# A change to a kernel

A Trainium2 kernel in raw Bass. Each change is traced through the code before it is run; then its result is given, and at the end why.

## The inputs

From the reference program:

~~~python
kernel_name = 'mk_adaln_ffn_d2_seqx_r4_a27a66'
~~~

The reference program's inputs, by name, type and shape:

~~~text
x: float32 [32, 64, 1024]
cond_128: float32 [32, 128]
fside_S_0: float32 [64]
L0_cond_weight: float32 [64, 16, 9]
L0_cond_c_weight: float32 [64, 128]
L0_ffn_w_up_codes: int32 [2818048]
L0_ffn_w_up_absmax: float32 [44032]
L0_ffn_b_up: float32 [2752]
L0_ffn_w_up_lora_a: float32 [1024, 16]
L0_ffn_w_up_lora_b: float32 [16, 2752]
L0_ffn_w_down_codes: int32 [2818048]
L0_ffn_w_down_absmax: float32 [44032]
L0_ffn_b_down: float32 [1024]
L0_ffn_w_down_lora_a: float32 [2752, 16]
L0_ffn_w_down_lora_b: float32 [16, 1024]
L1_cond_W0: float32 [128, 128]
L1_cond_b0: float32 [128]
L1_cond_W1: float32 [128, 128]
L1_cond_b1: float32 [128]
L1_cond_W2: float32 [128, 8]
L1_cond_b2: float32 [8]
L1_cond_weight: float32 [8, 64, 64, 1]
L1_cond_bias_k: float32 [8, 64]
L1_ffn_gate_w: float32 [8, 1024]
L1_ffn_gate_b: float32 [8]
L1_ffn_expert_w: float32 [8, 1024, 1024]
L1_ffn_expert_b: float32 [8, 1024]
~~~

## The kernel

This version passes the check below. Parts that the changes do not touch are left out, as marked.

~~~python
from contextlib import ExitStack
import concourse.bass as bass
import numpy as np
from concourse import mybir
F32 = mybir.dt.float32
F32R = mybir.dt.float32r
BF16 = mybir.dt.bfloat16
I32 = mybir.dt.int32
U32 = mybir.dt.uint32
ALU = mybir.AluOpType
ACT = mybir.ActivationFunctionType
AX = mybir.AxisListType
P = 128
B, CH, L = 32, 64, 1024
GROUPS, TAPS = 4, 9
GC = CH // GROUPS
J = P // GC
MB = L // J + 1
# ... lines 19 to 22 left out
CHUNK = 512
NC = N // CHUNK
CB = CHUNK // CH
JOBS = NC * UNITS
WT = 4 * UNITS
KT = L // P
R = 16
RS = 32
RK = 3 * RS
E = 8
# ... lines 33 to 39 stand in the diff
NS = (N + E * (ST - 1)) // ST
NSP = NS + 1
SC = NS * ST // P
ONEHOT = 5
EMPTY = 1 << 20
NF4 = np.array([-1.0, -0.6961928009986877, -0.5250730514526367, -0.39491748809814453, -0.28444138169288635,
                -0.18477343022823334, -0.09105003625154495, 0.0, 0.07958029955625534, 0.16093020141124725,
                0.24611230194568634, 0.33791524171829224, 0.44070982933044434, 0.5626170039176941,
                0.7229568362236023, 1.0], np.float32)
def nf4_terms():
    f, terms = NF4.astype(np.float64), []
# ... lines 51 to 61 left out
def wait(eng, sem, value):
    if isinstance(value, int) and value <= 0:
        return
    eng.wait_ge(sem, value)
# ... lines 66 to 71 left out
def program(nc, x_nat, x_conv, toep, cond_t, ctx_w_t, chan_bias, codes_up, codes_dn, am_up, am_dn, bias_up,
            lora_tab, lora_up_b, lora_dn_at, bias_dn, w0, b0, w1, b1, w2, b2, kern, kern_b, gate_t, gate_b, gate_pick,
            exp_w, exp_b, out):
    TERMS = nf4_terms()
    NCH = len(TERMS) - 1
    ctx = ExitStack()
    with ctx:
        def sem(name):
            return ctx.enter_context(nc.semaphore(name))
        def sb(stack, name, shape, dt=F32):
            return stack.enter_context(nc.sbuf_tensor(name, shape, dt))
# ... lines 83 to 87 left out
        ones = sb(ctx, "ones", [P, P])
# ... lines 89 to 94 left out
        conv = ExitStack()
# ... lines 96 to 110 left out
        low = ExitStack()
        wl = sb(low, "wl", [P, 2, 4, L], F32R)
        low.close()
        sb(conv, "even_whole", [P, 4, L])
        stage0 = sb(conv, "stage0", [P, KT, 2, CHUNK], F32R)
        conv.close()
        sb(conv, "even_whole_too", [P, 4, L])
        tz1 = sb(conv, "tz1", [P, 2, GROUPS, P])
        ctxd1 = sb(conv, "ctxd1", [P, B - LATE, CH], F32R)
        late_xcv = [sb(conv, f"late_xcv{i}", [P, 2, GROUPS, MB]) for i in range(1, 4)]
        conv.close()
        tail = ExitStack()
        sb(tail, "last_low", [P, 4, L])
        kerns = sb(tail, "kerns", [E, CH * CH])
# ... lines 125 to 130 stand in the diff
        dyn = ExitStack()
        z32 = sb(dyn, "z32", [P, 2, L])
        bdg = sb(dyn, "bdg", [P, TILES, P])
        gts = sb(dyn, "gts", [P, KT, GQ])
        zt = sb(dyn, "zt", [P, L])
        lt = sb(dyn, "lt", [P, 2, P])
        dyn.close()
        term = sb(late, "term", [P, 2, L])
        codes = sb(late, "codes", [P, 2, L], I32)
# ... lines 140 to 160 left out
        xcv = ((xcv0, *early_xcv), (xcv0, *late_xcv))
        tz, ctxd = (tz0, tz1), (ctxd0, ctxd1)
        stages = (stage0, stage1, stage2, ring)
# ... lines 164 to 174 left out
        before = sb(moe, "before", [P, E, E])
# ... lines 176 to 205 left out
        through = sb(moe, "through", [P, E], I32)
# ... lines 207 to 211 left out
        pair = [ctx.enter_context(nc.psum_tensor(f"pair{i}", [P, 1024], F32)) for i in range(4)]
        bank = [pair[i // 2][:, i % 2 * 512:(i % 2 + 1) * 512] for i in range(8)]
        ident_ready, ones_ready = sem("ident_ready"), sem("ones_ready")
        mlp_const, kerns_in, ffn_const = sem("mlp_const"), sem("kerns_in"), sem("ffn_const")
        mlp_mm, mlp_act, mlp_dve, att_ready = sem("mlp_mm"), sem("mlp_act"), sem("mlp_dve"), sem("att_ready")
        agg_mm, agg_ready, aggs_stored, bdg_zero = sem("agg_mm"), sem("agg_ready"), sem("aggs_stored"), sem("bdg_zero")
        aggb_mm, aggb_ready = sem("aggb_mm"), sem("aggb_ready")
        ctx_const, ctx_mm, ctx_split, mask_ready, ctxd_ready, tz_in = (sem(n) for n in (
            "ctx_const", "ctx_mm", "ctx_split", "mask_ready", "ctxd_ready", "tz_in"))
        xcv_in = [sem(f"xcv_in{i}") for i in range(4)]
        conv_mm, x1h_ready, x1l_ready = sem("conv_mm"), sem("x1h_ready"), sem("x1l_ready")
        x1_stored = [sem(f"x1_stored{i}") for i in range(NC)]
        acc_in = [sem(f"acc_in{i}") for i in range(NC)]
        codes_in = [sem(f"codes_in{i}") for i in range(2)]
# ... lines 226 to 231 stand in the diff
        x1_used = sem("x1_used")
        up_mm, relu_done, hh_ready, hl_ready = sem("up_mm"), sem("relu_done"), sem("hh_ready"), sem("hl_ready")
        dn_mm, acc_added = sem("dn_mm"), sem("acc_added")
        bdg_in = sem("bdg_in")
        bdn_in, bias_added = sem("bdn_in"), sem("bias_added")
        z_mm, z_ready, z_tr, zt_ready, gate_mm, lt_ready, pick_mm, logit_ready = (sem(n) for n in (
            "z_mm", "z_ready", "z_tr", "zt_ready", "gate_mm", "lt_ready", "pick_mm", "logit_ready"))
        gts_in, digits_ready = sem("gts_in"), sem("digits_ready")
        z_stored = [sem(f"z_stored{i}") for i in range(2)]
        x_stored = [sem(f"x_stored{i}") for i in range(2)]
        iotas, route_const, route_dve, route_mm, row_ready, slot_mm, table_ready, tiles_ready = (sem(n) for n in (
            "iotas", "route_const", "route_dve", "route_mm", "row_ready", "slot_mm", "table_ready", "tiles_ready"))
        zidx_ready, xidx_ready = sem("zidx_ready"), sem("xidx_ready")
        zg_in = [sem(f"zg_in{i}") for i in range(4)]
        xg_in = [sem(f"xg_in{i}") for i in range(4)]
        xb_in = [sem(f"xb_in{i}") for i in range(4)]
        wraw_in = [[sem(f"wraw_in{b}{i}") for i in range(KT)] for b in range(2)]
        whr_ready, wlr_ready, chunk_mm = sem("whr_ready"), sem("wlr_ready"), sem("chunk_mm")
# ... lines 250 to 255 stand in the diff
            return wh[:, 1 - n // 4 % 2, n % 4]
        def low_part(n):
            return wl[:, n // 4 % 2, n % 4]
        block = ctx.enter_context(nc.Block())
        MLP_CONSTS = 9
        @block.sync
        def _(sp):
            for dst, src in ((ct[:], cond_t), (cwt[:], ctx_w_t), (cbias[:], chan_bias)):
                sp.dma_start(dst, src).then_inc(ctx_const, 16)
            sp.dma_start(tz0[:], toep).then_inc(tz_in, 16)
            def load_pair(p):
# ... lines 267 to 273 stand in the diff
            def load_lora(i, n):
                wait(sp, lora_ready, i * 8 + n)
                src = lora_up_b if n % 4 < 2 else lora_dn_at
                sp.dma_start(lora_raw[:], src[bass.ds(i * 4 + 2 * (n // 4) + n % 2, 1)].rearrange(
                    "a r n -> (a r) n")).then_inc(lora_in, 16)
            def load_scales(i, n):
                t = i * 4 + 2 * (n // 4) + n % 2
                wait(sp, scaled, i * 8 + n)
                if n % 4 < 2:
                    sp.dma_start(am[:, 0:P].rearrange("p (o n) -> p o n", o=1), am_up[bass.ds(t, 1)].rearrange(
                        "a k (o n) -> (a k) o n", o=1).broadcast_to([16, 8, P])).then_inc(am_in, 16)
                else:
                    sp.dma_start(am[:], am_dn[bass.ds(t, 1)].broadcast_to([64, 2, L])).then_inc(am_in, 16)
            def load_x1(i, q):
                if isinstance(i, int) and i == 0 and q < 2 * NC:
                    sp.wait_ge(x1_stored[q % NC], 16 * KT)
                    sp.wait_ge(x1_stored[NC - 1], 16 * KT)
                for kt in range(KT):
                    if kt < KT - 1:
                        sp.wait_ge(x1_used, i * (8 * (KT - 1)) + (KT - 1) * (q - 1) + kt + 1)
                    else:
                        sp.wait_ge(up_mm, i * 8 + q)
                    sp.dma_start(ring[:, kt].rearrange("p s t -> p (s t)").bitcast(F32),
                                 x1_dram[q % NC, kt]).then_inc(x1_in[kt], 16)
# ... lines 298 to 321 stand in the diff
            sp.wait_ge(up_mm, 1)
            sp.wait_ge(x1_stored[0], 16 * KT)
            sp.dma_start(tz1[:], toep).then_inc(tz_in, 16)
            for p in range(LATE // 2, B // 2):
                load_pair(p)
            load_codes(0, 4)
            load_lora(0, 4)
            for i in rounds(sp, UNITS // 2, last=True):
                for k in range(8):
                    if not isinstance(i, int) or i == 0 or k < 7:
                        load_codes(i, k + 5)
                    load_scales(i, k + 4)
                    if not isinstance(i, int) or i == 0 or k < 7:
# ... lines 335 to 337 left out
            sp.wait_ge(scaled, WT)
            sp.wait_ge(ab_mm, WT)
            for dst, src in ((cta[:], cond_t), (w0s[:], w0), (b0s[:], b0), (w1s[:], w1), (b1s[:], b1), (w2s[:], w2),
                             (b2s[:], b2), (kernb[:], kern_b), (gbs[:], gate_b)):
                sp.dma_start(dst, src).then_inc(mlp_const, 16)
            sp.dma_start(bdn[:], bias_dn.broadcast_to([P, L])).then_inc(bdn_in, 16)
            sp.wait_ge(dn_mm, TILES * (UNITS - 1))
            sp.dma_start(kerns[:], kern).then_inc(kerns_in, 16)
            load_x1(UNITS // 2, 2)
            load_x1(UNITS // 2, 3)
            def store_rows(c):
                for t in range(CT * c, CT * (c + 1)):
                    sp.wait_ge(acc_added, TILES * (UNITS - 1) + t + 1)
                    sp.dma_start(x_dram[t * P:(t + 1) * P], acc[:, t]).then_inc(x_stored[t % 2], 16)
            sp.dma_start(pick[:], gate_pick).then_inc(gts_in, 16)
            sp.wait_ge(bdg_zero, 1)
            sp.dma_start(gts[:], gate_t).then_inc(gts_in, 16)
# ... lines 355 to 358 left out
            def load_expert(e):
                for kt in range(KT):
                    if e > 1:
                        sp.wait_ge(wraw_in[e % 2][kt], 16 * (e // 2 + e % 2))
                    else:
                        sp.wait_ge(z_ready, KT * e + kt + 1)
                    sp.dma_start(wraw[:, e % 2, kt], exp_w[e, :, kt]).then_inc(wraw_in[e % 2][kt], 16)
            for kt in range(KT):
                sp.sem_inc(wraw_in[1][kt], 16)
            load_expert(0)
            load_expert(1)
            sp.wait_ge(tiles_ready, TABLES)
            for e in range(2, E):
                done = sp.value_load(through[0:1, e - 1:e], min_val=1, max_val=NS * KT + 1)
                sp.wait_ge(wlr_ready, done)
                load_expert(e)
        @block.gpsimd
        def _(pool):
            last_row = pool.to_reg(N - 1)
            nc.gpsimd.memset(ident[:], 0.0).then_inc(ident_ready, 1)
            nc.gpsimd.memset(ones[:], 1.0).then_inc(ones_ready, 1)
            pool.wait_ge(ident_ready, 1)
            nc.gpsimd.affine_select(out=ident[:], in_=ident[:], compare_op=ALU.not_equal, fill=1.0, base=0,
                                    pattern=[[-1, P]], channel_multiplier=1).then_inc(ident_ready, 1)
# ... lines 383 to 400 stand in the diff
                store_x1(3, kt)
            with pool.Fori(1, UNITS // 2) as i:
                for c in range(NC):
                    pool.wait_ge(acc_added, i * 32 + 4 * (c + 1))
                    pool.dma_start(acc[:, bass.ds(i + (CT * c - 1), 1)].rearrange("p a l -> p (a l)"),
                                   x_nat[bass.ds(i * P + (CT * c - 1) * P, P)], accum_op=ALU.add).then_inc(acc_in[c], 16)
            pool.wait_ge(term_ready, NCH * WT)
            nc.gpsimd.memset(bdg[:], 0.0).then_inc(bdg_zero, 1)
            pool.wait_ge(agg_ready, 2)
            for c in range(4):
                pool.dma_start(bd_dram.rearrange("b i o -> b (i o)").rearrange("b (g c n) -> c b g n", g=2, c=4)[c],
                               aggs[c * B:(c + 1) * B].rearrange("b (g n) -> b g n", g=2)).then_inc(aggs_stored, 16)
# ... lines 413 to 424 left out
            for i in rounds(pool, TILES // 2):
                for k in range(2):
                    wait(pool, z_ready, i * 2 + k + 1)
# ... lines 428 to 432 left out
            def gather_z(i, s):
                wait(pool, tr_mm, i * 4 + s - 3)
                pool.sem_inc(pool_passed, 1)
                rows = zidx[:, s % 4:s % 4 + 1]
                if isinstance(i, int) and 4 * i + s < 3:
                    rows = table[:, s:s + 1]
# ... lines 439 to 487 left out
        def _(act):
# ... lines 489 to 491 left out
            nc.scalar.activation(ctxp[:], bank[3][:, 0:CH], ACT.Copy).then_inc(ctx_split, 1)
            def perceptron(step):
                if step == 0:
                    act.wait_ge(mlp_mm, 1)
                    nc.scalar.activation(hid1[:], bank[2][:, 0:B], ACT.Gelu, bias=b0s[:, 0:1]).then_inc(mlp_act, 1)
                elif step == 1:
                    act.wait_ge(mlp_mm, 2)
                    nc.scalar.activation(hid2[:], bank[3][:, 0:B], ACT.Gelu, bias=b1s[:, 0:1]).then_inc(mlp_act, 1)
# ... lines 500 to 503 left out
            def aggregated(g):
                act.wait_ge(agg_mm, g + 1)
                nc.scalar.activation(aggs[:, g * 512:(g + 1) * 512], bank[2 + g], ACT.Copy).then_inc(agg_ready, 1)
            def look(out, n, m):
                sign, scale, bend = TERMS[m]
                return nc.scalar.activation(out, codes[:, n % 2], ACT.Relu, scale=scale, bias=-scale * bend)
            def head(i, n):
                act.wait_ge(codes_in[n % 2], i * 64 + 16 * (n // 2 + 1))
                unit = n // 4 - 2
                if isinstance(i, int) and i == 0 and n == 4:
                    act.wait_ge(conv_mm, B)
                if n % 4 < 2:
                    wait(act, up_mm, i * 8 + 4 * unit + 4)
                else:
                    wait(act, dn_mm, i * 32 + 4 * (4 * unit + 4))
                look(whole(n), n, 0).then_inc(head_ready, 1)
            def ramps(i, n, terms):
                for m in terms:
# ... lines 522 to 527 stand in the diff
                nc.scalar.activation(lora_t[:, n % 2], lora_raw[:], ACT.Copy).then_inc(lora_high_ready, 1)
            def high(i, n):
                act.wait_ge(w_ready, i * 8 + n + 1 + (n >= 4 and n % 4 == 0))
                nc.scalar.activation(high_part(n), whole(n), ACT.Copy).then_inc(wh_ready, 1)
            def relu(i, q):
                act.wait_ge(up_mm, i * 8 + q + 1)
                act.sem_inc(act_passed, 1)
                for s in range(2):
                    nc.scalar.activation(bank[s], bank[s], ACT.Relu,
                                         bias=bup[:, bass.ds(i * 4 + 2 * (q // 4) + s, 1)]).then_inc(relu_done, 1)
                wait(act, dn_mm, i * 32 + 4 * (q - 1))
# ... lines 539 to 589 stand in the diff
                    if not early and k % 4 in (0, 3):
                        high(i, k + 3)
                    lora_high(i, k + 4)
                    if k % 4 == 2:
                        ramps(i, k + 4, (3, 4))
                        high(i, k + 2)
                        high(i, k + 3)
                        ramps(i, k + 4, (5, 6))
                    else:
                        head(i, k + 4)
                        ramps(i, k + 4, range(1, 7))
                    if not early:
                        relu(i, k + 1)
# ... lines 603 to 616 left out
            def z_bias(i, p):
                act.wait_ge(z_mm, i * 2 + p + 1)
                wait(act, z_stored[p % 2], i * 16 + 16 * (p // 2))
# ... lines 620 to 652 left out
        def _(dve):
            def perceptron(step):
# ... lines 655 to 669 left out
                else:
                    dve.wait_ge(aggb_mm, 1)
                    for c in range(2):
                        rows = slice(64 * c, 64 * c + 64)
# ... lines 674 to 676 left out
            nc.vector.tensor_tensor(mask[:], ident[:, 0:B], ident[:, B:2 * B], ALU.add).then_inc(mask_ready, 1)
            dve.wait_ge(ctx_split, 1)
            nc.vector.tensor_tensor(ctxp[B:2 * B], bank[3][B:2 * B, 0:CH], ctxp[B:2 * B], ALU.subtract).then_inc(ctx_split, 1)
            dve.wait_ge(ctx_split, 2)
            dve.wait_ge(mask_ready, 1)
            def context(first, last):
                dst, at = (ctxd[0], first) if first < LATE else (ctxd[1], first - LATE)
                n = last - first
                nc.vector.tensor_tensor(dst[:, at:at + n], ctxp[:].rearrange("p (b o) -> p b o", b=1).broadcast_to([P, n, CH]),
                                        mask[:, first:last].rearrange("p (b o) -> p b o", o=1).broadcast_to([P, n, CH]),
                                        ALU.mult).then_inc(ctxd_ready, 1)
            context(0, CB)
            context(CB, LATE)
            def add_ramps(i, n, terms):
                for m in terms:
                    e = NCH * n + m - 1
                    dve.wait_ge(term_ready, i * (8 * NCH) + e + 1)
                    if m == 1:
                        dve.wait_ge(head_ready, i * 8 + n + 1)
                    else:
                        dve.wait_ge(term_added, i * (8 * NCH) + e)
                    op = ALU.add if TERMS[m][0] > 0 else ALU.subtract
# ... lines 699 to 705 stand in the diff
                else:
                    tile, by = whole(n), am[:]
                nc.vector.tensor_tensor(tile, tile, by, ALU.mult).then_inc(scaled, 1)
            def add_lora(i, n):
                if n >= 4 and n % 4 < 2:
# ... lines 711 to 715 left out
                nc.vector.tensor_tensor(whole(n), whole(n), pair[1][:], ALU.add).then_inc(w_ready, 1)
            def add_half(i, n, h):
# ... lines 718 to 720 left out
                nc.vector.tensor_tensor(both, both, pair[1][:].rearrange("p (c s n) -> p s c n", c=4, n=P),
                                        ALU.add).then_inc(w_ready, 1)
            def lora_low(i, n):
                dve.wait_ge(lora_high_ready, i * 8 + n + 1)
                nc.vector.tensor_tensor(lora_t[2 * RS:RK, n % 2], lora_raw[2 * RS:RK], lora_t[2 * RS:RK, n % 2],
                                        ALU.subtract).then_inc(lora_ready, 1)
            def low(i, n):
                dve.wait_ge(wh_ready, i * 8 + n + 1)
                nc.vector.tensor_tensor(low_part(n), whole(n), high_part(n), ALU.subtract).then_inc(wl_ready, 1)
            def hidden_low(i, q):
                dve.wait_ge(hh_ready, i * 8 + q + 1)
                h = 2 * (q % 2)
                nc.vector.tensor_tensor(hl[:, h:h + 2], pair[0][:].rearrange("p (s t) -> p s t", s=2), hh[:, h:h + 2],
                                        ALU.subtract).then_inc(hl_ready, 1)
            def add_down(i, q, j):
                dve.wait_ge(dn_mm, i * 32 + 4 * q + j + 1)
                a = acc[:, CT * (q % NC) + j]
                if isinstance(i, int) and i == 0 and q < NC:
                    dve.wait_ge(up_mm, 2 + q // 2)
                    dve.wait_ge(x1_stored[1 + q // 2], 16 * KT)
                    nc.vector.tensor_copy(a, pair[2 + j % 2][:]).then_inc(acc_added, 1)
                    return
                if j == 0 and q >= NC and not isinstance(i, int):
                    dve.wait_ge(acc_in[q - NC], i * 16)
                dve.wait_ge(acc_added, i * 32 + 4 * (q - NC) + j + 1)
# ... lines 746 to 805 stand in the diff
                        add_ramps(i, k + 4, (1,))
                        lora_low(i, k + 4)
                        add_ramps(i, k + 4, (2,))
                        add_down(i, k, 0)
                        add_ramps(i, k + 4, (3, 4))
                        add_down(i, k, 1)
                        add_ramps(i, k + 4, (5, 6, 7))
                    else:
                        if k % 4 != 2:
                            add_ramps(i, k + 4, (1,))
                        if k % 4 in (0, 3):
                            low(i, k + 3)
                        lora_low(i, k + 4)
# ... lines 819 to 986 left out
        def _(pe):
            mm = nc.tensor.matmul
# ... lines 989 to 996 left out
            mm(bank[3][:, 0:CH], ones[0:1, :], cbias[:], start=False, stop=True).then_inc(ctx_mm, 1)
            def perceptron(step):
                if step == 0:
                    pe.wait_ge(mlp_const, 16 * MLP_CONSTS)
                    pe.wait_ge(w_ready, WT)
                    mm(bank[2][:, 0:B], w0s[:], cta[:, 0:B], start=True, stop=True).then_inc(mlp_mm, 1)
                elif step == 1:
                    pe.wait_ge(mlp_act, 1)
                    mm(bank[3][:, 0:B], w1s[:], hid1[:], start=True, stop=True).then_inc(mlp_mm, 1)
                elif step == 2:
                    pe.wait_ge(mlp_act, 2)
                    mm(bank[3][0:B, 0:E], hid2[:], w2s[:], start=True, stop=False)
                    mm(bank[3][0:B, 0:E], ones[0:1, 0:B], b2s[:], start=False, stop=True).then_inc(mlp_mm, 1)
                elif step == 3:
                    pe.wait_ge(mlp_dve, 4)
                    nc.tensor.transpose(bank[2][0:E, 0:B], satt[:, E:2 * E], ident[0:B, 0:B]).then_inc(mlp_mm, 1)
                else:
                    pe.wait_ge(att_ready, 1)
                    mm(bank[3][:, 0:B], kernb[:], att_t[:], start=True, stop=True).then_inc(aggb_mm, 1)
            def aggregate(g):
                pe.wait_ge(aggb_ready, 2)
                pe.wait_ge(kerns_in, 16)
                for c in range(4):
# ... lines 1020 to 1042 stand in the diff
                wait(pe, w_ready, i * 8 + n - 1 + h)
                for c in range(4):
                    ins = mm(pair[1][:, c * 2 * P:(c + 1) * 2 * P], lora[:, (4 * h + c) * P:(4 * h + c + 1) * P],
                             lora_t[:].rearrange("p s n -> p (s n)"), start=True, stop=True)
                ins.then_inc(ab_mm, 1)
            def lora_product(i, n):
# ... lines 1049 to 1053 left out
                wait(pe, w_ready, i * 8 + n)
                for h in range(2):
                    if n % 4 < 2:
                        for c in range(4):
                            ins = mm(bank[2 + h][:, c * P:(c + 1) * P], lora[:, (4 * h + c) * P:(4 * h + c + 1) * P],
                                     lora_t[:, n % 2], start=True, stop=True)
                    else:
                        ins = mm(bank[2 + h], lora_t[:, n % 2], lora[:, h * 512:(h + 1) * 512], start=True, stop=True)
                ins.then_inc(ab_mm, 1)
            def up(i, q, between=None, halves=None):
                pe.wait_ge(wl_ready, i * 8 + 4 * (q // 4) + 2)
                wait(pe, hl_ready, i * 8 + q)
                for kt in range(KT):
                    if isinstance(i, int) and i == 0 and q < NC:
                        parts = stages[q]
                        if kt == 0:
                            pe.wait_ge(x1l_ready, CB * (q + 1))
                    else:
                        parts = ring
                        pe.wait_ge(x1_in[kt], i * 128 + 16 * (q - NC + 1))
                    for s in range(2):
                        c = slice(kt * P, (kt + 1) * P)
                        n = 4 * (q // 4) + s
                        ins = three(bank[s], high_part(n)[:, c], low_part(n)[:, c], parts[:, kt, 0], parts[:, kt, 1],
# ... lines 1078 to 1085 left out
            def down(i, q, between=None):
# ... lines 1087 to 1089 left out
                for j in range(CT):
                    wait(pe, acc_added, i * 32 + 4 * q + j - 1)
                    c = slice(j * P, (j + 1) * P)
                    for dh in range(2):
                        d = slice(dh * 512, (dh + 1) * 512)
                        for s in range(2):
                            n = 4 * (q // 4) + 2 + s
                            ins = three(bank[4 + 2 * (j % 2) + dh], hh[:, 2 * hp + s, c], hl[:, 2 * hp + s, c],
                                        high_part(n)[:, d], low_part(n)[:, d], s == 0, s == 1)
                    ins.then_inc(dn_mm, 1)
                    if j == 1 and between:
                        lora_product(*between)
            def last_whole(sums, c, hp, last):
                for dh in range(2):
                    d = slice(dh * 512, (dh + 1) * 512)
                    ins = three(sums[dh], hh[:, 2 * hp, c], hl[:, 2 * hp, c], high_part(2)[:, d], low_part(2)[:, d],
                                not last, last)
                return ins
            def last_halves(sums, c, hp, last):
                for k, (a, b) in enumerate(((hh, high_part(3)), (hh, low_part(3)), (hl, high_part(3)))):
                    for dh in range(2):
                        rows, d = slice(dh * 64, (dh + 1) * 64), slice(dh * 512, (dh + 1) * 512)
                        ins = mm(sums[dh], a[rows, 2 * hp + 1, c], b[rows, d], start=k == 0 and not last, stop=k == 2 and last)
                return ins
            def last_down(q):
# ... lines 1115 to 1117 left out
                for j in range(CT):
                    wait(pe, acc_added, i * 32 + 4 * q + j - 1)
                    c = slice(j * P, (j + 1) * P)
                    sums = [bank[4 + 2 * (j % 2) + dh] for dh in range(2)]
                    for k in (j % 2, 1 - j % 2):
                        ins = last_halves(sums, c, hp, k != j % 2) if k else last_whole(sums, c, hp, k != j % 2)
# ... lines 1124 to 1145 stand in the diff
                    down(i, k, (i, k + 4))
            for k in range(NC):
                if k < NC - 1:
                    up(UNITS // 2, k + 1).then_inc(up_mm, 1)
                    perceptron(2 * k)
                last_down(k)
                if k < 2:
                    perceptron(2 * k + 1)
            def z_product(i, p):
                wait(pe, z_ready, i * 2 + p - 1)
                for h in range(2):
                    rows = acc[:, i * 2 + p, h * 512:(h + 1) * 512]
                    ins = mm(bank[4 * (p % 2) + h], bdg[:, i * 2 + p], rows,
                             start=True, stop=True)
                ins.then_inc(z_mm, 1)
            def z_transposed(i, p):
                pe.wait_ge(z_ready, i * 2 + p + 1)
                wait(pe, zt_ready, i * 2 + p)
                for kt in range(KT):
                    ins = nc.tensor.transpose(pair[1][:, kt * P:(kt + 1) * P], z32[:, p % 2, kt * P:(kt + 1) * P], ident[:])
                ins.then_inc(z_tr, 1)
            def gate(i, p):
                pe.wait_ge(zt_ready, i * 2 + p + 1)
                wait(pe, lt_ready, i * 2 + p - 1)
                for kt in range(KT):
                    ins = mm(bank[6 + p][kt % 4 * GQ:(kt % 4 + 1) * GQ, 0:P], gts[:, kt], zt[:, kt * P:(kt + 1) * P],
                             start=kt < 4, stop=kt >= 4)
                ins.then_inc(gate_mm, 1)
# ... lines 1174 to 1203 left out
            for j in range(1, TILES):
                ins = mm(bank[0][:, j * E:P], ones_b[:], oh[:, 0:TILES - j].rearrange("p t e -> p (t e)"),
# ... lines 1206 to 1211 left out
            for t in range(TILES):
                pe.wait_ge(row_ready, t + 1)
                ins = mm(bank[3][:, 0:2 * SC], atrow[:, t], atcol[:, t].rearrange("p d c -> p (d c)"), start=t == 0,
# ... lines 1215 to 1220 left out
            def rows_transposed(i, s):
                pe.wait_ge(zg_in[s % 4], i * 16 + 16 * (s // 4 + 1))
                wait(pe, ztl_ready, i * 4 + s - 1)
                for kt in range(KT):
                    ins = nc.tensor.transpose(pair[2 + s % 2][:, kt * P:(kt + 1) * P], zg[:, s % 4, kt * P:(kt + 1) * P], ident[:])
                ins.then_inc(tr_mm, 1)
            def product(i, s):
                pe.wait_ge(ztl_ready, i * 4 + s + 1)
                wait(pe, y_ready, i * 4 + s - 1)
                for kt in range(KT):
                    pe.wait_ge(wlr_ready, i * 32 + KT * s + kt + 2)
                    for h in range(2):
                        d = slice(h * 512, (h + 1) * 512)
                        ins = three(bank[2 * (s % 2) + h], zth[:, s % 2, kt], ztl[:, s % 2, kt], whr[:, kt, d],
                                    wlr[:, kt, d], kt == 0, kt == KT - 1)
                    ins.then_inc(chunk_mm, 1)
# ... lines 1237 to 1245 left out
def layouts(x, cond_128, fside_S_0, L0_cond_weight, L0_cond_c_weight, L0_ffn_w_up_codes, L0_ffn_w_up_absmax,
            L0_ffn_b_up, L0_ffn_w_up_lora_a, L0_ffn_w_up_lora_b, L0_ffn_w_down_codes, L0_ffn_w_down_absmax, L0_ffn_b_down,
            L0_ffn_w_down_lora_a, L0_ffn_w_down_lora_b, L1_cond_W0, L1_cond_b0, L1_cond_W1, L1_cond_b1, L1_cond_W2,
            L1_cond_b2, L1_cond_weight, L1_cond_bias_k, L1_ffn_gate_w, L1_ffn_gate_b, L1_ffn_expert_w, L1_ffn_expert_b):
    def padded(a, axis, size):
        room = [(0, 0)] * a.ndim
        room[axis] = (0, size - a.shape[axis])
# ... lines 1253 to 1267 stand in the diff
    cu = tiles(L0_ffn_w_up_codes.reshape(HID, P, J)).transpose(0, 2, 3, 1)
    au = tiles(L0_ffn_w_up_absmax.reshape(HID, 16)).transpose(0, 2, 1)
    ad = L0_ffn_w_down_absmax.reshape(L, HID // 64).T
    ad = np.concatenate([ad, ad[-1:]]).reshape(NT, 2, L)
    kern = L1_cond_weight[..., 0]
    bias_up = tiles(L0_ffn_b_up)
    cd = tiles(L0_ffn_w_down_codes.reshape(L, HID).T)
    lora_a = tiles(L0_ffn_w_down_lora_a).transpose(0, 2, 1)
    lora_b = tiles(L0_ffn_w_up_lora_b.T).transpose(0, 2, 1)
    nothing = np.zeros_like(lora_a)
    return dict(
        x_nat=x.reshape(N, L), x_conv=x_conv, toep=toep.reshape(P, 2, GROUPS, P), cond_t=np.tile(cond_128.T, (1, P // B)),
        ctx_w_t=L0_cond_c_weight.T, chan_bias=fside_S_0.reshape(1, CH), codes_up=cu.reshape(NT, P, L), codes_dn=cd,
# ... lines 1281 to 1301 left out
~~~

## The check

Each version is built for the chip and then run in the instruction-level simulator with its race detector on. The run must end, and the outputs must be finite and agree with the reference within bounds. A version can fail by a data race, a semaphore race, a deadlock, NaN or inf, wrong values, a read of memory that it has not written, or a refusal by the build. The simulator fills memory that was never written with NaN and refuses most reads of bytes that still belong to an earlier tile.

## Change 1, to the kernel above

~~~diff
--- before.py
+++ after.py
@@ -33,7 +33,7 @@
 TILES = N // P
 CT = TILES // NC
 LATE = 24
-FIRST = 21
+HP = P // 2
 GQ = 32
 ST = P
 TABLES = 8
@@ -125,6 +125,8 @@
         aggs = sb(tail, "aggs", [P, 2 * 512])
         tail.close()
         wf = sb(late, "wf", [P, 2, 4, L])
+        odd = sb(conv, "odd", [P, 2, L])
+        conv.close()
         wh = sb(late, "wh", [P, 2, 4, L], F32R)
         hh = sb(late, "hh", [P, 4, CHUNK], F32R)
         hl = sb(late, "hl", [P, 4, CHUNK], F32R)
@@ -226,6 +228,7 @@
         lora_in, lora_split, lora_high_ready, lora_ready = (sem(n) for n in (
             "lora_in", "lora_split", "lora_high_ready", "lora_ready"))
         am_in = sem("am_in")
+        odd_ready, odd_added, turn_mm = sem("odd_ready"), sem("odd_added"), sem("turn_mm")
         head_ready, term_ready, term_added, scaled, ab_mm, w_ready, wh_ready, wl_ready = (sem(n) for n in (
             "head_ready", "term_ready", "term_added", "scaled", "ab_mm", "w_ready", "wh_ready", "wl_ready"))
         x1_in = [sem(f"x1_in{i}") for i in range(KT)]
@@ -250,6 +253,8 @@
         tr_mm, zth_ready, ztl_ready, y_ready = sem("tr_mm"), sem("zth_ready"), sem("ztl_ready"), sem("y_ready")
         out_done = [sem(f"out_done{i}") for i in range(4)]
         act_passed, pool_passed, dve_passed = sem("act_passed"), sem("pool_passed"), sem("dve_passed")
+        def odd_term(e):
+            return odd[:, e % 2]
         def whole(n):
             return wf[:, n // 4 % 2, n % 4]
         def high_part(n):
@@ -267,7 +272,10 @@
                 wait(sp, conv_mm, 2 * p - 6)
                 sp.dma_start(xcv[2 * p // LATE][p % 4][:], x_conv[:, 2 * p:2 * p + 2]).then_inc(xcv_in[p % 4], 16)
             def load_codes(i, n):
-                wait(sp, term_ready, i * (8 * NCH) + NCH * (n - 1))
+                if isinstance(i, int) and i == 0 and n == 3:
+                    sp.wait_ge(odd_ready, NCH)
+                else:
+                    wait(sp, term_ready, i * (8 * NCH) + NCH * (n - 1))
                 src = codes_up if n % 4 < 2 else codes_dn
                 sp.dma_start(codes[:, n % 2], src[bass.ds(i * 4 + 2 * (n // 4) + n % 2, 1)].rearrange(
                     "a p n -> p (a n)")).then_inc(codes_in[n % 2], 16)
@@ -298,24 +306,21 @@
             load_pair(0)
             load_codes(0, 0)
             load_pair(1)
+            load_codes(0, 1)
             load_pair(2)
             load_lora(0, 0)
             load_scales(0, 0)
-            load_pair(3)
-            load_codes(0, 1)
-            load_pair(4)
+            for p in range(3, 8):
+                load_pair(p)
             load_lora(0, 1)
-            load_pair(5)
-            load_pair(6)
-            load_pair(7)
             load_pair(8)
+            load_pair(9)
+            load_codes(0, 2)
+            load_pair(10)
             load_scales(0, 1)
-            load_codes(0, 2)
-            load_pair(9)
-            load_pair(10)
-            load_lora(0, 2)
             load_pair(11)
             load_codes(0, 3)
+            load_lora(0, 2)
             load_scales(0, 2)
             load_lora(0, 3)
             load_scales(0, 3)
@@ -383,18 +388,30 @@
             def store_x1(c, kt):
                 pool.dma_start(x1_dram[c, kt], stages[c][:, kt].rearrange("p s t -> p (s t)").bitcast(F32)
                                ).then_inc(x1_stored[c], 16)
-            pool.wait_ge(x1l_ready, CB)
-            for kt in range(KT):
-                pool.wait_ge(conv_mm, CB + 1 + kt)
+            def add_odd(n, m):
+                e = NCH * (n // 2) + m - 1
+                pool.wait_ge(odd_ready, e + 1)
+                if m == 1:
+                    pool.wait_ge(head_ready, n + 1)
+                else:
+                    pool.wait_ge(odd_added, e)
+                op = ALU.add if TERMS[m][0] > 0 else ALU.subtract
+                nc.gpsimd.tensor_tensor(whole(n), whole(n), odd_term(e), op).then_inc(odd_added, 1)
+            for m in range(1, NCH + 1):
+                add_odd(1, m)
+                if m > 3:
+                    pool.wait_ge(x1l_ready, CB)
+                    store_x1(0, m - 4)
+            for kt in range(4, KT):
                 store_x1(0, kt)
             pool.wait_ge(x1l_ready, 2 * CB)
             for kt in range(KT):
-                pool.wait_ge(conv_mm, min(2 * CB + 1 + kt, FIRST))
                 store_x1(1, kt)
             pool.wait_ge(x1l_ready, 3 * CB)
-            for kt in range(KT):
-                pool.wait_ge(x1_used, KT - 1 + kt)
-                store_x1(2, kt)
+            for m in range(1, NCH + 1):
+                add_odd(3, m)
+                store_x1(2, m - 1)
+            store_x1(2, KT - 1)
             pool.wait_ge(x1l_ready, 4 * CB)
             for kt in range(KT):
                 wait(pool, dn_mm, kt // 2)
@@ -522,6 +539,15 @@
                     e = NCH * n + m - 1
                     wait(act, term_added, i * (8 * NCH) + e - 1)
                     look(term[:, e % 2], n, m).then_inc(term_ready, 1)
+            def odd_ramps(n, terms):
+                for m in terms:
+                    e = NCH * (n // 2) + m - 1
+                    wait(act, odd_added, e - 1)
+                    look(odd_term(e), n, m).then_inc(odd_ready, 1)
+            def odd_passed(n):
+                act.wait_ge(term_added, NCH * n)
+                act.wait_ge(odd_ready, NCH * (n + 1) // 2)
+                act.sem_inc(term_ready, NCH)
             def lora_high(i, n):
                 act.wait_ge(lora_in, i * 128 + 16 * (n + 1))
                 wait(act, ab_mm, i * 8 + n - (n % 4 != 2))
@@ -539,51 +565,56 @@
                 act.wait_ge(relu_done, i * 16 + 2 * (q + 1))
                 h = 2 * (q % 2)
                 nc.scalar.activation(hh[:, h:h + 2], pair[0][:].rearrange("p (s t) -> p s t", s=2), ACT.Copy).then_inc(hh_ready, 1)
-            def conv_high(k):
-                c, col = k // CB, k % CB * CH
-                act.wait_ge(conv_mm, k + 1)
-                nc.scalar.activation(stages[c][:, :, 0, col:col + CH], bank[4 + k % 4].rearrange("p (j o) -> p j o", j=J),
-                                     ACT.Copy).then_inc(x1h_ready, 1)
-            for k in range(FIRST):
-                conv_high(k)
-                if k == 0:
-                    head(0, 0)
-                if k < 3:
-                    ramps(0, 0, (k + 1,))
-                elif k == 3:
+            def conv_high(p):
+                c, col = 2 * p // CB, 2 * p % CB * CH
+                act.wait_ge(conv_mm, 2 * p + 2)
+                nc.scalar.activation(stages[c][:, :, 0, col:col + 2 * CH].rearrange("p j (b o) -> p j b o", b=2),
+                                     pair[2 + p % 2][:].rearrange("p (b j o) -> p j b o", b=2, j=J),
+                                     ACT.Copy).then_inc(x1h_ready, 2)
+            head(0, 0)
+            ramps(0, 0, (1,))
+            for p in range(LATE // 2):
+                conv_high(p)
+                if p == 0:
+                    ramps(0, 0, (2, 3))
+                elif p == 1:
+                    head(0, 1)
+                elif p == 3:
                     act.wait_ge(ffn_const, 32)
                     nc.scalar.activation(lora[:], lora_f[:], ACT.Copy).then_inc(lora_split, 1)
                     lora_high(0, 0)
-                elif k < 8:
-                    ramps(0, 0, (k,))
-                elif k == 8:
-                    head(0, 1)
-                elif k == 9:
-                    ramps(0, 1, (1,))
-                elif k == 10:
+                elif p < 7:
+                    ramps(0, 0, ((4,), None, (5,), (6,), (7,))[p - 2])
+                elif p == 7:
+                    lora_high(0, 1)
+                elif p == 8:
                     high(0, 0)
-                    lora_high(0, 1)
-                elif k < 17:
-                    ramps(0, 1, (k - 9,))
-                elif k == 17:
+                elif p == 9:
+                    odd_passed(1)
                     head(0, 2)
-                elif k == 18:
-                    ramps(0, 2, (1,))
-                elif k == 20:
+                elif p == 10:
                     high(0, 1)
+                if 0 < p < NCH + 1:
+                    odd_ramps(1, (p,))
             lora_high(0, 2)
-            ramps(0, 2, range(2, 8))
+            ramps(0, 2, (1,))
+            head(0, 3)
+            odd_ramps(3, (1,))
+            ramps(0, 2, (2, 3))
+            odd_ramps(3, (2,))
+            ramps(0, 2, (4, 5))
+            odd_ramps(3, (3,))
+            ramps(0, 2, (6, 7))
+            relu(0, 0)
+            odd_ramps(3, (4,))
             high(0, 2)
-            relu(0, 0)
-            for k in range(FIRST, LATE):
-                conv_high(k)
-            head(0, 3)
             lora_high(0, 3)
-            ramps(0, 3, range(1, 8))
+            odd_ramps(3, (5, 6, 7))
+            relu(0, 1)
             high(0, 3)
-            relu(0, 1)
-            for k in range(LATE, B):
-                conv_high(k)
+            for p in range(LATE // 2, B // 2):
+                conv_high(p)
+            odd_passed(3)
             for i in rounds(act, UNITS // 2):
                 for k in range(8):
                     early = isinstance(i, int) and k == 0
@@ -699,7 +730,12 @@
                     nc.vector.tensor_tensor(whole(n), whole(n), term[:, e % 2], op).then_inc(term_added, 1)
             def scale(i, n):
                 dve.wait_ge(am_in, i * 128 + 16 * (n + 1))
-                dve.wait_ge(term_added, i * (8 * NCH) + NCH * (n + 1))
+                if isinstance(i, int) and i == 0 and n in (1, 3):
+                    dve.wait_ge(odd_added, NCH * (n + 1) // 2)
+                    dve.wait_ge(term_added, NCH * n)
+                    dve.sem_inc(term_added, NCH)
+                else:
+                    dve.wait_ge(term_added, i * (8 * NCH) + NCH * (n + 1))
                 if n % 4 < 2:
                     tile = whole(n).rearrange("p (k n) -> p k n", n=P)
                     by = am[:, 0:P].rearrange("p (o n) -> p o n", o=1).broadcast_to([P, KT, P])
@@ -746,60 +782,52 @@
                 if isinstance(i, int) and i == UNITS // 2:
                     dve.wait_ge(bias_added, 4 * q + j + 1)
                 nc.vector.tensor_tensor(a, a, pair[2 + j % 2][:], ALU.add).then_inc(acc_added, 1)
-            def conv_low(k):
-                c, col = k // CB, k % CB * CH
-                dve.wait_ge(x1h_ready, k + 1)
-                nc.vector.tensor_tensor(stages[c][:, :, 1, col:col + CH], bank[4 + k % 4].rearrange("p (j o) -> p j o", j=J),
-                                        stages[c][:, :, 0, col:col + CH], ALU.subtract).then_inc(x1l_ready, 1)
-            for k in range(FIRST):
-                conv_low(k)
-                if k < 3:
-                    add_ramps(0, 0, (k + 1,))
-                elif k == 3:
+            def conv_low(p):
+                c, col = 2 * p // CB, 2 * p % CB * CH
+                dve.wait_ge(x1h_ready, 2 * p + 2)
+                parts = stages[c][:, :, :, col:col + 2 * CH].rearrange("p j s (b o) -> p s j b o", b=2)
+                nc.vector.tensor_tensor(parts[:, 1], pair[2 + p % 2][:].rearrange("p (b j o) -> p j b o", b=2, j=J),
+                                        parts[:, 0], ALU.subtract).then_inc(x1l_ready, 2)
+            add_ramps(0, 0, (1,))
+            for p in range(LATE // 2):
+                conv_low(p)
+                if p == 0:
+                    add_ramps(0, 0, (2, 3))
+                elif p == 3:
                     dve.wait_ge(lora_split, 1)
                     nc.vector.tensor_tensor(lora[RS:2 * RS], lora_f[RS:2 * RS], lora[RS:2 * RS],
                                             ALU.subtract).then_inc(lora_split, 1)
                     lora_low(0, 0)
-                elif k < 8:
-                    add_ramps(0, 0, (k,))
-                elif k == 8:
+                elif 1 < p < 7:
+                    add_ramps(0, 0, ((4,), None, (5,), (6,), (7,))[p - 2])
+                elif p == 7:
                     scale(0, 0)
-                elif k == 9:
+                    lora_low(0, 1)
+                elif p == 8:
                     add_lora(0, 0)
-                elif k == 10:
-                    add_ramps(0, 1, (1,))
-                elif k == 11:
+                elif p == 9:
                     low(0, 0)
-                    lora_low(0, 1)
-                elif k < 18:
-                    add_ramps(0, 1, (k - 10,))
-                elif k == 18:
                     scale(0, 1)
-                elif k == 19:
+                elif p == 10:
                     add_lora(0, 1)
-                else:
-                    add_ramps(0, 2, (1,))
             low(0, 1)
             lora_low(0, 2)
-            add_ramps(0, 2, range(2, 8))
+            add_ramps(0, 2, range(1, 8))
             scale(0, 2)
             add_lora(0, 2)
-            low(0, 2)
             dve.wait_ge(up_mm, 1)
             dve.wait_ge(x1_stored[0], 16 * KT)
             context(LATE, B)
             hidden_low(0, 0)
-            for k in range(FIRST, LATE):
-                conv_low(k)
-            add_ramps(0, 3, (1,))
+            low(0, 2)
             lora_low(0, 3)
-            add_ramps(0, 3, range(2, 8))
             scale(0, 3)
             add_lora(0, 3)
+            hidden_low(0, 1)
+            conv_low(LATE // 2)
             low(0, 3)
-            hidden_low(0, 1)
-            for k in range(LATE, B):
-                conv_low(k)
+            for p in range(LATE // 2 + 1, B // 2):
+                conv_low(p)
             for i in rounds(dve, UNITS // 2):
                 for k in range(8):
                     if isinstance(i, int) and k == 0:
@@ -1020,23 +1048,32 @@
                     j = 4 * g + c
                     ins = mm(bank[2 + g][c * B:(c + 1) * B], att_t[:], kerns[:, j * 512:(j + 1) * 512], start=True, stop=True)
                 ins.then_inc(agg_mm, 1)
-            def conv(k):
-                h, p = k // LATE, k // 2
-                if k % 2 == 0:
-                    pe.wait_ge(xcv_in[p % 4], 16 * (p // 4 + 1))
+            def conv(p):
+                h, k = 2 * p // LATE, 2 * p
+                pe.wait_ge(xcv_in[p % 4], 16 * (p // 4 + 1))
                 if k in (0, LATE):
                     pe.wait_ge(tz_in, 16 * (h + 1))
                 if k in (0, CB, LATE):
                     pe.wait_ge(ctxd_ready, (0, CB, LATE).index(k) + 1)
-                wait(pe, x1l_ready, k - 3)
-                whole_bank = bank[4 + k % 4].rearrange("p (j o) -> p j o", j=J)
-                mm(whole_bank, ones[:].bitcast(F32R), ctxd[h][:, k - LATE * h:k - LATE * h + 1].broadcast_to([P, J, CH]),
-                   start=True, stop=False)
-                for g in range(GROUPS):
-                    for d in range(2):
-                        ins = mm(whole_bank[:, :, g * GC:(g + 1) * GC], xcv[h][p % 4][:, k % 2, g, d:d + P], tz[h][:, d, g],
-                                 start=False, stop=g == GROUPS - 1 and d == 1)
-                ins.then_inc(conv_mm, 1)
+                wait(pe, x1l_ready, k - 2)
+                sums = [bank[4 + (k + b) % 4].rearrange("p (j o) -> p j o", j=J) for b in range(2)]
+                for turn in range(2):
+                    for g in range(GROUPS):
+                        for part in (1, 0):
+                            for r in range(2):
+                                rows, b, d = slice(r * HP, (r + 1) * HP), r ^ turn, r ^ part
+                                js = slice(0, J) if part else slice(r * J // 2, (r + 1) * J // 2)
+                                ins = mm(sums[b][:, js, g * GC:(g + 1) * GC], xcv[h][p % 4][rows, b, g, d:d + P],
+                                         tz[h][rows, d, g, js.start * GC:js.stop * GC], start=turn == g == 0 and part == 1,
+                                         stop=turn == 1 and part == 0 and g == GROUPS - 1)
+                                if turn == 0 and part == 0 and g == GROUPS - 1:
+                                    ins.then_inc(turn_mm, 1)
+                    if turn == 0:
+                        for b in range(2):
+                            mm(sums[b], ones[:].bitcast(F32R), ctxd[h][:, k + b - LATE * h:k + b + 1 - LATE * h].broadcast_to(
+                                [P, J, CH]), start=False, stop=False)
+                        pe.wait_ge(turn_mm, 2 * (p + 1))
+                ins.then_inc(conv_mm, 2)
             def lora_pair(i, n, h):
                 if h == 0:
                     pe.wait_ge(lora_ready, i * 8 + n + 1)
@@ -1124,22 +1161,20 @@
                     ins.then_inc(dn_mm, 1)
                     if q == 2 and 0 < j < 3:
                         aggregate(j - 1)
-            for k in range(FIRST):
-                conv(k)
-                if k == 6:
+            for p in range(LATE // 2):
+                conv(p)
+                if p == 7:
                     pe.wait_ge(lora_split, 2)
                     lora_product(0, 0)
-                elif k == 15:
+                elif p == 9:
                     lora_product(0, 1)
             up(0, 0, (0, 2)).then_inc(up_mm, 1)
-            for k in range(FIRST, LATE):
-                conv(k)
             for i in rounds(pe, UNITS // 2):
                 for k in range(8):
                     if isinstance(i, int) and k == 0:
                         up(i, k + 1, (0, 3)).then_inc(up_mm, 1)
-                        for b in range(LATE, B):
-                            conv(b)
+                        for p in range(LATE // 2, B // 2):
+                            conv(p)
                         pe.wait_ge(x1l_ready, B)
                     else:
                         up(i, k + 1, halves=(i, k + 3) if k % 4 == 2 else None).then_inc(up_mm, 1)
@@ -1253,15 +1288,15 @@
         return np.pad(a, room)
     half = TAPS // 2
     xp = np.pad(x, ((0, 0), (0, 0), (half, J * MB - L - half)))
-    x_conv = xp.reshape(B, GROUPS, GC, MB, J).transpose(2, 4, 0, 1, 3).reshape(P, B, GROUPS, MB)
+    x_conv = xp.reshape(B, GROUPS, GC, MB, J).transpose(4, 2, 0, 1, 3).reshape(P, B, GROUPS, MB)
     w = L0_cond_weight.reshape(GROUPS, GC, GC, TAPS)
-    toep = np.zeros((GC, J, 2, GROUPS, J, GC), w.dtype)
+    toep = np.zeros((J, GC, 2, GROUPS, J, GC), w.dtype)
     for d in range(2):
         for jp in range(J):
             for j in range(J):
                 tap = J * d + jp - j
                 if 0 <= tap < TAPS:
-                    toep[:, jp, d, :, j, :] = w[:, :, :, tap].transpose(2, 0, 1)
+                    toep[jp, :, d, :, j, :] = w[:, :, :, tap].transpose(2, 0, 1)
     def tiles(a):
         full = a[:HID - 64].reshape(NT - 1, 2, 64, *a.shape[1:]).swapaxes(1, 2).reshape(NT - 1, P, *a.shape[1:])
         return np.concatenate([full, a[None, HID - 64:].repeat(2, 0).reshape(1, P, *a.shape[1:])])
~~~

### Trace

1. Hunks in order.
- `FIRST` goes, `HP = 64` comes.
- SBUF `odd` [P, 2, L] is opened on `conv` after `wf` and closed before `wh`.
- Semaphores `odd_ready`, `odd_added`, `turn_mm`; helper `odd_term`.
- `load_codes(0, 3)` waits on `odd_ready`; SP load order changes.
- Pool gains `add_odd` for n = 1, 3 between the `store_x1` DMAs, and loses waits on `conv_mm` and `x1_used`.
- ACT gains `odd_ramps` and `odd_passed`; `conv_high` becomes pairwise over `pair[2 + p % 2]`.
- DVE `scale` changes for n = 1, 3; `conv_low` becomes pairwise.
- PE `conv` is pairwise, in 64-row halves over banks 4..7, in two turns.
- Host layouts of `x_conv` and `toep` swap GC and J.

2. Host layout. J = 8, GC = 16. `transpose(4, 2, 0, 1, 3)` puts partition = jp*16 + channel. `toep[jp, :, d, :, j, :]` has shape (GC in, GROUPS, GC out), which `transpose(2, 0, 1)` supplies. The two agree.

3. Do the half products cover every tap? tap = 8d + jp - j must lie in 0..8. Row half r = 0 has jp 0..3: d = 0 needs j <= jp, so j 0..3, and `js = slice(0, 4)` for part 0; d = 1 needs j >= jp, the full slice for part 1. Half r = 1 has jp 4..7: d = 1 needs j >= jp, so j 4..7, part 0 with `slice(4, 8)`; d = 0 is full. All taps are present, and moving widths 64 and 128 match the outputs.

4. Start flags. `start=turn == g == 0 and part == 1` is true once per bank: r = 0 on sums[0], r = 1 on sums[1]. The start clears the bits of the bank over all four quadrants; g = 1..3 part 1 then overwrites and part 0 adds. In turn 1 everything adds. The values are right.

5. Can two row tiles meet in one bank? In turn 0, r = 0 writes bank 4 and r = 1 bank 5; turn 1 swaps. `pe.wait_ge(turn_mm, 2 * (p + 1))` follows two increments per pair, one by each half's last product: for p = 0 it needs 2, for p = 15 it needs 32, both reached. The 128-row context product uses all row groups, so it is not a second tile beside a half. The Trainium skill has matmuls complete in program order and warns only about different row tiles; the semaphore separates those.

6. Bank reuse. Pair p reuses banks of p - 2, finished at `x1l_ready` 2(p-2)+2 = k - 2, the value waited on. For k = 4 it is 2, for k = 30 it is 28. Evacuation: `conv_high` waits for 2p + 2, `conv_low` for `x1h_ready` 2p + 2. Closed.

7. Odd counters. NCH is 7 (`ramps` runs 1..7). n = 1 gives e = 0..6, n = 3 gives 7..13. ACT waits `odd_added` e - 1 before reusing slot e % 2, so Pool has read e - 2. Pool waits `odd_ready` e + 1. `scale(0, 1)` waits for 7 and `scale(0, 3)` for 14. `term_added` then gains 7 each time on DVE, and `odd_passed` adds 7 to `term_ready`. `codes[:, 1]` is reloaded for n = 3 after `odd_ready` 7. These close.

8. Which bytes does `odd` hold? Per partition `wl` and `wf` are 2*4*1024*4 = 32 KiB each. `low.close()`, the two `conv.close()` calls and `tail.close()` all precede `wf = sb(late, "wf", ...)`, so `wf` starts at the same base A as `wl` did, provided the unseen lines left `conv` empty before `low`. Does the code confirm that? `head(i, n)` makes `whole(n)` wait for `up_mm` or `dn_mm` of the unit two earlier, whose only data in that cell can be `low_part`; so `wl` and `wf` are one region. Also `sb(conv, "even_whole", [P, 4, L])` reserves exactly `wf[:, 0]`.

9. After that 16 KiB reserve comes `stage0` [P, KT, 2, CHUNK] = 8*2*512*4 = 32 KiB, at A+16K..A+48K. It covers `wf[:, 1]` and the first 16 KiB after `wf`, which is `wh[:, 0]`. This fits `high_part`, `wh[:, 1 - n // 4 % 2, n % 4]`: unit 0 (n < 4) uses `wh[:, 1]`, leaving `wh[:, 0]` to `stage0`.

10. `odd` follows `wf`, so it is at A+32K..A+40K. In `stage0` one kt is 4 KiB, so `odd[:, 0]` is `stage0[:, 4]` and `odd[:, 1]` is `stage0[:, 5]`. Is `stage0` idle when `odd` is written? CB = 8, so pairs 0..3 fill `stages[0]`. ACT runs `conv_high(1)` and then, still at p = 1, `odd_ramps(1, (1,))`, writing `odd[:, 0]`. Its waits are `wait(act, odd_added, -1)`, which returns at once, and in `head(0, 1)` `codes_in[1]` only.

11. Meanwhile DVE `conv_low(1)` waits for `x1h_ready` 4, reads `parts[:, 0]` and writes `parts[:, 1]` for all kt, columns 128..255, kt = 4 included. ACT has no wait on `x1l_ready` for that pair before its write. The two accesses to `stage0[:, 4]` are unordered, on different engines. At p = 2 and p = 3 ACT writes odd slots 1 and 0 again, beside `conv_low(2)` and `conv_low(3)`. Later `store_x1(0, 4)` and `up(0, 0)` at kt = 4, 5 read these bytes as x1, so the values would be ruined as well.

12. Second overlap: after `even_whole_too`, `tz1` (4096), `ctxd1` (2048) and three `late_xcv` of 4128 bytes run from A+16384 to A+34912, past A+32768, so the last `late_xcv` lies over the start of `odd`. SP's `load_pair(15)` waits only for `conv_mm` 24 and the `up_mm` 1 and `x1_stored[0]` before it, while `odd_ramps(3, ...)` and Pool's reads can still run. Another unordered pair.

13. Later use of `wh[:, 0, 0:2]`: `high(0, 4)` waits for `w_ready` 6, behind `scale(0, 3)` and `odd_added` 14. That one closes.

14. Pool's removed waits on `conv_mm` and `x1_used` before `store_x1` were pacing; the `x1l_ready` waits for 8, 16, 24 still cover each chunk. Operands of `add_odd` are all SBUF, legal for Pool.

15. Weighing: the convolution rewrite and counters hold. The placement of `odd` inside `stage0` does not. Nothing orders ACT's first odd ramp against DVE's `conv_low(1)`, early in every run and before wrong values could reach an output. The forecast is a data race in SBUF. The residual doubt is the left-out allocation lines.

Verdict before the run: it fails with a data race (chance of passing: 10 in 100).

### Result

The version failed with a data race.

~~~text
RaceCondition: Single-core race (core 0)
WRITE(odd) without proper synchronization with prior op READ(stage0) which is DVE instruction #6, but this WRITE is only synchronized with DVE instructions through #5.
Prior Instruction I-3992 : DVE TensorTensor out=[dt.float32r@stage0_set+512:[[8192, 128], [1024, 8], [1, 128]]] in=[dt.float32@pair2_set:[[1024, 128], [64, 8], [512, 2], [1, 64]], dt.float32r@stage0_set:[[8192, 128], [1024, 8], [1, 128]]] op=AluOpType.subtract  update:S[x1l_ready]+=2
Current Instruction I-1750 : ACT Activation out=[dt.float32@odd_set:[[2048, 128], [1, 1024]]] in=[dt.int32@codes_set+1024:[[2048, 128], [1, 1024]], -0.3502591699361801, 0.03010423481464386, 0] func=ActivationFunctionType.Relu  update:S[odd_ready]++1
~~~

## Trying a fix

Steps 10 and 11 found it: ACT I-1750 writes `odd` unordered with DVE I-3992's read of `stage0`, pair 1. A repair needs 8 KiB idle throughout; `hl`'s 4*512*4 bytes match, and one wait for `odd_added` 14 guards their handover. This also clears step 12's overlap.

~~~diff
--- before.py
+++ after.py
@@ -126,8 +126,8 @@
         tail.close()
         wf = sb(late, "wf", [P, 2, 4, L])
+        wh = sb(late, "wh", [P, 2, 4, L], F32R)
+        hh = sb(late, "hh", [P, 4, CHUNK], F32R)
         odd = sb(conv, "odd", [P, 2, L])
         conv.close()
-        wh = sb(late, "wh", [P, 2, 4, L], F32R)
-        hh = sb(late, "hh", [P, 4, CHUNK], F32R)
         hl = sb(late, "hl", [P, 4, CHUNK], F32R)
         dyn = ExitStack()
@@ -819,4 +819,5 @@
             dve.wait_ge(x1_stored[0], 16 * KT)
             context(LATE, B)
+            dve.wait_ge(odd_added, 2 * NCH)
             hidden_low(0, 0)
             low(0, 2)
~~~

`stage0` ends below `hl`, and the first write of `hl`, in `hidden_low(0, 0)`, now follows Pool's last read of `odd`. The wait should not deadlock: ACT's remaining odd ramps need `w_ready` 3 at most, which DVE gives before it. No space is added. The risk is a left-out early tensor over `hl`, or a second fault in the convolution that the race hid; passing is likelier than not. Chance of passing: 77 in 100.

The patched version passed the check.

The pass confirms the new place of `odd` and the wait together; neither was run alone, nor on a chip. "pair 1" is false: the message's offset 0 and `pair2_set` are pair 0. That `hl` is otherwise idle rested on left-out lines. This is a cure. `hidden_low(0, 0)`, and `up(0, 1)` behind it, no longer overlap Pool's adds for n = 3; 13 would do there, since `scale(0, 3)` already waits for 14.

## Why change 1 failed

The reported pair is ACT's first odd ramp against `conv_low(0)`, not `conv_low(1)`. ACT's latest wait on DVE before that write is `term_added` 1, in `ramps(0, 0, (2, 3))`. It proves DVE's instructions only through the first `add_ramps`, which DVE runs just before `conv_low(0)`. `conv_high(1)` waits for `conv_mm` 4, but PE's `conv(1)` waits on no `x1l_ready`, since k - 2 is 0, so it carries no proof that `conv_low(0)` has ended.

The deciding rule, which the message states, is that a write into shared bytes must be ordered after the earlier read. Before the change these bytes above `wf` belonged to `wh[:, 0]`, whose first write, `high(0, 4)`, waits for `w_ready` 6, which DVE gives only after its waits for `up_mm` 1 and `x1_stored[0]`, so after the last uses of `stage0`.

A chip would be harmed: the Trainium skill's architecture overview calls unsynchronised engine access to the same memory a hazard, and the ramps also overwrite x1 before `store_x1(0, 4)` (not run).

The trace in hindsight. The forecast was right. Steps 8 to 11 decided it. Steps 11 and 15 name `conv_low(1)`; that pair is unordered too, but the reported one is `conv_low(0)`, which the trace missed. Step 11, "ACT writes odd slots 1 and 0 again": slot 1 (e = 1) is written there for the first time. Step 8's common base rested on left-out lines; the message settles that `odd` and `stage0` overlap. Step 12's second overlap recounts correctly: 16384 + 4096 + 2048 + 3 * 4128 = 34912, past 32768. Its "waits only" leaves out waits that SP passes earlier, such as `scaled` 3 in `load_scales(0, 3)`; the ramps m = 4 and 6 for n = 3, which write `odd[:, 0]`, stay unordered with that load all the same. The patched version does not have the overlap, since `odd` has moved past `wh` and `hh`.

To carry over. When a change adds a buffer to an overlaid SBUF stack, compute its byte range against every tensor that shares the region. For each overlap, see which tensor uses the shared bytes first, and find what orders the other's first write to those bytes after every access to them for the first one's data, up to the last use, not only after the nearest one. The new buffer may be the second, as `odd` was after `stage0`, or the first, as `odd` is before `hl` in the patch.
